# A change to a kernel

A Trainium2 kernel in raw Bass. Each change is traced through the code before it is run; then its result is given, and at the end why.

## The inputs

From the reference program:

~~~python
kernel_name = 'mk_seq_postln_d2_jaxref_r4_341c7e'
~~~

The reference program's inputs, by name, type and shape:

~~~text
L0_attn_x: float32 [4, 512, 512]
L0_attn_qk_w: float32 [512, 512]
L0_attn_vg_w: float32 [1024, 512]
L0_attn_o_w: float32 [512, 512]
L0_attn_a_w: float32 [16, 512]
L0_attn_b_w: float32 [16, 512]
L0_attn_b_bias: float32 [16]
L0_attn_beta_bias: float32 [16]
L0_attn_A_log: float32 [16]
L0_attn_dt_bias: float32 [16]
L0_attn_q_conv_w: float32 [256, 1, 4]
L0_attn_k_conv_w: float32 [256, 1, 4]
L0_attn_v_conv_w: float32 [512, 1, 4]
L0_ffn_gate_weight: float32 [8, 512]
L0_ffn_gate_up_weights: float32 [8, 704, 512]
L0_ffn_down_weights: float32 [8, 512, 352]
L0_ffn_shared_gate_up: float32 [1408, 512]
L0_ffn_shared_down: float32 [512, 704]
L1_attn_in_proj_w: float32 [2048, 512]
L1_attn_conv_w: float32 [1024, 4]
L1_attn_conv_b: float32 [1024]
L1_attn_x_proj_w: float32 [160, 1024]
L1_attn_dt_proj_w: float32 [1024, 128]
L1_attn_dt_proj_b: float32 [1024]
L1_attn_A_log: float32 [1024, 16]
L1_attn_D: float32 [1024]
L1_attn_out_proj_w: float32 [512, 1024]
L1_ffn_W_up: float32 [2048, 512]
L1_ffn_W_gate: float32 [2048, 512]
L1_ffn_W_down: float32 [512, 2048]
~~~

## The kernel

This version passes the check below. Parts that the changes do not touch are left out, as marked.

~~~python
from contextlib import ExitStack
import numpy as np
import concourse.bass as bass
from concourse import mybir
F32 = mybir.dt.float32
F32R = mybir.dt.float32r
U32 = mybir.dt.uint32
ALU = mybir.AluOpType
ACT = mybir.ActivationFunctionType
AX_X = mybir.AxisListType.X
ds = bass.ds
P = 128
B, T, D = 4, 512, 512
KT = D // P
# ... lines 15 to 26 left out
DI, NS, DTR = 1024, 16, 128
NDT = DI // P
# ... lines 29 to 42 left out
def build(nc, a, out):
    ctx = ExitStack()
    with ctx:
# ... lines 46 to 52 left out
        def rview(at, size, pat=None, **kw):
# ... lines 54 to 75 left out
        def view(at, size, pat=None, **kw):
# ... lines 77 to 117 left out
        c0 = [0]
# ... lines 119 to 134 left out
        mamd = const(NDT)
        malog = const(NDT * NS).rearrange("p (c n) -> p c n", c=NDT)
# ... lines 137 to 140 left out
        negA2 = sb("negA2", [P, NDT * NS])
# ... lines 142 to 144 left out
        psum = ctx.enter_context(nc.psum_tensor("psum", [P, 8, 512], F32))
# ... lines 146 to 150 left out
        names = """consts xload wload conv_mm first_ok conv_ok qs_ok vs_ok g_mm g_free g_out vt_out ab_mm gt_mm
        gt_a gt_d gt_row sq_ok nrm_mm std_ok rinv_ok bc_mm bc_used ab_used dch ach pch ini
        kx_ok g1_mm g_ev m_out m_in t_out t_in v_in pt_ok vb_ok
        kx2_ok qx_ok tx_ok ax_ok kt_mm kdx_ok ks_mm r_ok tr_mm vn_ok st_mm s_ok o_mm o_ok
        osq_ok ostd_ok on_ok o_out ol_in gl_in xl_in ot_mm on2 y_mm x_ok
# ... lines 156 to 162 stand in the diff
        s = {n: sem(n) for n in names}
        lnsq = tmpA[:]
        lnstd = dec[:, 0:2].rearrange("p a t -> p (a t)")
        lnrs = dec[:, 2:4].rearrange("p a t -> p (a t)")
        ot = view(17664, 2048, "p (t c) -> p t c", t=KT)
# ... lines 168 to 186 left out
        xpw = view(8192, NDT * (DTR + 2 * NS), "p (k m) -> p k m", k=NDT)
        dtw = view(9472, DI)
        cw = view(10496, 2048, "p (s w) -> p s w", s=2)
        xdt = view(12544, 512)
        bcs = view(13056, 512)
        xs = view(13568, 8192, "p (s c t) -> p s c t", s=2, c=NDT)
# ... lines 193 to 219 left out
        def ln_act(act, q):
            square_act(act, q)
            root_act(act, q)
        def square_act(act, q):
            act.wait_ge(s["ln_c"], q + 1)
            nc.scalar.activation(lnsq, x[:, :, (q % B) * T:(q % B + 1) * T], ACT.Square).then_inc(s["ln_sq"], 1)
        def root_act(act, q):
            act.wait_ge(s["ln_var"], q + 1)
            nc.scalar.activation(lnstd, psum[:, 7], ACT.Sqrt, bias=epsc[:, 1:2]).then_inc(s["ln_std"], 1)
        def ln_dve(dve, q):
            center_dve(dve, q)
            scale_dve(dve, q)
        def center_dve(dve, q):
            v = nc.vector
            xb = x[:, :, (q % B) * T:(q % B + 1) * T]
            dve.wait_ge(s["ln_mean"], q + 1)
            v.tensor_tensor(xb, xb, psum[:, 7].unsqueeze(1).broadcast_to([P, KT, T]), ALU.subtract).then_inc(s["ln_c"], 1)
        def scale_dve(dve, q):
            v = nc.vector
            xb = x[:, :, (q % B) * T:(q % B + 1) * T]
            dve.wait_ge(s["ln_std"], q + 1)
            v.reciprocal(lnrs, lnstd).then_inc(s["ln_c2"], 1)
            dve.wait_ge(s["ln_c2"], q + 1)
            v.tensor_tensor(xb, xb, lnrs.unsqueeze(1).broadcast_to([P, KT, T]), ALU.mult).then_inc(s["ln_done"], 1)
        def ln_pe(pe, q):
            mean_pe(pe, q)
            var_pe(pe, q)
        def mean_pe(pe, q):
            mm = nc.tensor.matmul
            pe.wait_ge(s["x_ok"], q + 1)
            xb = x[:, :, (q % B) * T:(q % B + 1) * T]
            for k in range(KT):
                ins = mm(psum[:, 7], onesd[:], xb[:, k], start=(k == 0), stop=(k == KT - 1))
            ins.then_inc(s["ln_mean"], 1)
        def var_pe(pe, q):
            mm = nc.tensor.matmul
            pe.wait_ge(s["ln_sq"], q + 1)
            for k in range(KT):
                ins = mm(psum[:, 7], onesd[:], lnsq[:, k], start=(k == 0), stop=(k == KT - 1))
            ins.then_inc(s["ln_var"], 1)
        block = ctx.enter_context(nc.Block())
        def moe_sync(sp):
# ... lines 262 to 265 left out
                        sp.wait_ge(s["f_gs"], n + 1)
                        sp.dma_start(gu[:, u], a["gu0"][ds(4 * g + u, 1)].rearrange("o p w -> p (o w)")).then_inc(s[f"f_gin{u}"], 16)
                        sp.wait_ge(s["f_ds"], n + 1)
                        sp.dma_start(dn[:, u], a["dn0"][ds(4 * g + u, 1)].rearrange("o p w -> p (o w)")).then_inc(s[f"f_din{u}"], 16)
# ... lines 270 to 281 stand in the diff
            sp.dma_start(dtw, a["dtw"]).then_inc(s["xw_in"], 16)
            def load(kind, b, i):
                n = slot_of(kind, b) + i
                sp.wait_ge(s["cw_used"], n + 1)
                src = a["inw"][:, i + 4 * (kind == "z")] if kind != "out" else a["outw"][:, i]
                sp.dma_start(cw[:, n % 2], src).then_inc(s[f"cw_in{n % 2}"], 16)
            def store_bc(b):
                sp.wait_ge(s["xd_ok"], 2 * b + 1)
                sp.dma_start(bc_scr[b], bcs[0:2 * NS]).then_inc(s["bc_out"], 16)
                sp.wait_ge(s["bc_out"], 16 * (b + 1))
            def fill_bc(f):
                if f >= 2:
                    sp.wait_ge(s["hc_ok"], 4 * (f - 1))
                for w in range(2):
                    n0 = w * NS + 2 * (f % 8)
                    sp.dma_start(BC[:, f % 2, w].rearrange("p n t -> p (n t)"),
                                 bc_scr[f // 16, n0:n0 + 2].rearrange("n t -> (n t)").partition_broadcast(P)
                                 ).then_inc(s[f"bc_in{f % 2}"], 16)
            for i in range(4):
                load("x", 0, i)
            store_bc(0)
# ... lines 303 to 317 stand in the diff
                    if ITS * b + it + 1 < ITS * B:
                        fill_bc(ITS * b + it + 1)
            for i in range(1, 4):
                load("z", B - 1, i)
            for i in range(4):
                load("out", B - 1, i)
# ... lines 324 to 333 left out
        def moe_pool(pool):
# ... lines 335 to 337 left out
            pool.sem_inc(s["f_m1"], 2)
            pool.sem_inc(s["f_act"], 2)
            with pool.Fori(0, B * NC0 // 2) as h:
                for u in range(2):
# ... lines 342 to 344 left out
                    nc.gpsimd.tensor_tensor(hm[:, u], hs[:, u], hu[:, u], ALU.mult).then_inc(s["f_m1"], 1)
# ... lines 346 to 348 left out
                    nc.gpsimd.tensor_tensor(ha[:, u], hm[:, u], hc[:, u], ALU.mult).then_inc(s["f_act"], 1)
        def scan_pool(pool):
            for b in range(B):
                for it in range(ITS):
                    h, f = it // 8, ITS * b + it
                    if it % 8 == 0:
                        pool.wait_ge(s["du_ok"], 2 * b + h + 1)
                    pool.wait_ge(s[f"bc_in{f % 2}"], 32 * (f // 2 + 1))
                    for q in range(4):
                        k, j = 4 * f + q, 4 * h + 2 * (q % 2)
                        pool.wait_ge(s["red_mm"], k + 1)
                        nc.gpsimd.tensor_tensor(dB[:, q], du[:, j:j + 2],
                                                BC[:, f % 2, 0, q // 2].unsqueeze(1).broadcast_to([P, 2, T]),
                                                ALU.mult).then_inc(s["db_ok"], 1)
        def ternary_pool(pool):
            pool.sem_inc(s["t_act"], 2)
            with pool.Fori(0, B * NC1 // 2) as h:
                for u in range(2):
# ... lines 367 to 370 left out
                    nc.gpsimd.tensor_tensor(ta[:, u], ts[:, u], tu[:, u], ALU.mult).then_inc(s["t_act"], 1)
        def route_act(act, b):
# ... lines 373 to 377 left out
            nc.scalar.copy(cbh[0:E, b], psum[0:E, 7]).then_inc(s["cb_ok"], 1)
        def moe_act(act):
            act.sem_inc(s["f_s"], 1)
            act.sem_inc(s["f_up"], 1)
            act.sem_inc(s["f_cb"], 1)
            def evac(n, u):
# ... lines 384 to 387 left out
                nc.scalar.copy(hu[:, u % 2], psum[:, 5]).then_inc(s["f_up"], 1)
                act.wait_ge(s["f_c"], n + 5)
                act.wait_ge(s["f_act"], n + 1)
                nc.scalar.copy(hc[:, u % 2], psum[:, 6]).then_inc(s["f_cb"], 1)
                act.wait_ge(s["f_act"], n + 3)
                act.wait_ge(s["f_du"], n + 3)
                nc.scalar.copy(hah[:, u % 2], ha[:, u % 2]).then_inc(s["f_hh"], 1)
            def round_x(b):
                if b >= 2:
                    act.wait_ge(s["y_mm"], B + b - 1)
                nc.scalar.copy(xh[:, b % 2], x[:, :, b * T:(b + 1) * T]).then_inc(s["xh_ok"], 1)
            act.wait_ge(s["ln_done"], B)
            round_x(0)
            for b in range(B):
                for u in range(4):
# ... lines 403 to 405 left out
                    if u == 2 and b:
                        ln_act(act, B + b - 1)
# ... lines 408 to 410 left out
            ln_act(act, 2 * B - 1)
        def scan_act(act):
            act.sem_inc(s["dt_ok"], 2)
# ... lines 414 to 417 left out
            def first_tap(b, c):
                act.wait_ge(s["c_mm"], NDT * b + c + 1)
                if b and c < 2:
                    act.wait_ge(s["sp_f"], 2 * b)
                if c >= 2:
                    act.wait_ge(s["c_sil"], NDT * b + c - 1)
                nc.scalar.activation(cacc[:, c % 2], psum[:, 4 + c % 2], ACT.Identity, scale=mamc[:, c, 3:4],
                                     bias=mamc[:, c, 4:5]).then_inc(s["c_first"], 1)
# ... lines 426 to 443 stand in the diff
                ch.link(nc.scalar.activation(spe, dt[:, b % 2, 4 * h:4 * h + 4].rearrange("p c t -> p (c t)"), ACT.Abs))
                nc.scalar.activation(spe, spe, ACT.Exp, scale=-1.0).then_inc(s["sp_a"], 1)
            def log_half(b, h):
                act.wait_ge(s["sp_d"], 2 * b + h + 1)
                nc.scalar.activation(spu, spu, ACT.Ln).then_inc(s["sp_a"], 1)
            def decays(b, it, q):
                h, k = it // 8, 4 * (ITS * b + it) + q
                if it % 8 == 0 and q == 0:
                    act.wait_ge(s["sp_f"], 2 * b + h + 1)
                act.wait_ge(s["sc"], 2 * k + 2)
                n = 2 * (it % 8) + q // 2
                for i in range(2):
                    j = 4 * h + 2 * (q % 2) + i
                    ins = nc.scalar.activation(dA[:, q % 2, i], dt[:, b % 2, j], ACT.Exp, scale=negA2[:, j * NS + n:j * NS + n + 1])
                ins.then_inc(s["da_ok"], 1)
            def sums_out(b, h):
                act.wait_ge(s["red_mm"], 4 + 4 * (ITS * b + 8 * h + 8))
                for i in range(4):
                    nc.scalar.copy(dt[:, b % 2, 4 * h + i], psum[:, i]).then_inc(s["ys_ok"], 1)
            for c in range(NDT + 1):
                if c < NDT:
# ... lines 465 to 509 stand in the diff
            act.sem_inc(s["t_up"], 1)
            act.wait_ge(s["ln_done"], 3 * B)
            for w in range(2):
                act.wait_ge(s["tw_in"], 16)
# ... lines 514 to 524 left out
            def evac(n, u):
# ... lines 526 to 532 left out
                nc.scalar.copy(tah[u], ta[:, u % 2]).then_inc(s["th_ok"], 1)
            for b in range(B):
# ... lines 535 to 537 left out
                nc.scalar.copy(txh, x[:, :, b * T:(b + 1) * T]).then_inc(s["xh_ok"], 1)
# ... lines 539 to 548 left out
        def route_dve(dve, b, ch):
# ... lines 550 to 565 left out
            v.tensor_tensor(r_m1, r_m0, r_inv.unsqueeze(2).broadcast_to([P, 4, E]), ALU.mult).then_inc(s["rt_d"], 1)
# ... lines 567 to 570 left out
        def residual_only(dve, q):
            xb = x[:, :, (q % B) * T:(q % B + 1) * T]
            dve.wait_ge(s["y_mm"], q + 1)
            nc.vector.tensor_tensor(xb, xb, psum[:, 0:4], ALU.add).then_inc(s["x_ok"], 1)
# ... lines 575 to 623 left out
        def residual_dve(dve, q):
            xb = x[:, :, (q % B) * T:(q % B + 1) * T]
            dve.wait_ge(s["y_mm"], q + 1)
            nc.vector.tensor_tensor(xb, xb, psum[:, 0:4], ALU.add).then_inc(s["x_ok"], 1)
            dve.wait_ge(s["x_ok"], q + 1)
            ln_dve(dve, q)
        def scan_dve(dve):
            v = nc.vector
            ch = Chain(dve, s["dch2"])
            dve.sem_inc(s["c_ok"], 2)
            dve.sem_inc(s["sc"], 4)
            def conv(b, c):
                dve.wait_ge(s["c_first"], NDT * b + c + 1)
                o, ps = cacc[:, c % 2], psum[:, 4 + c % 2]
                for j in (1, 2, 3):
                    ins = v.scalar_tensor_tensor(out=o[:, j:], in0=ps[:, 0:T - j], scalar=mamc[:, c, 3 - j:4 - j],
                                                 in1=o[:, j:], op0=ALU.mult, op1=ALU.add)
                    if j < 3:
                        ch.link(ins)
                ins.then_inc(s["c_ok"], 1)
            def log1p_parts(b, h):
                dve.wait_ge(s["sp_a"], 4 * b + 2 * h + 1)
                ch.link(v.tensor_scalar(spu, spe, 1.0, None, ALU.add))
                v.scalar_tensor_tensor(out=spe, in0=spu, scalar=-1.0, in1=spe, op0=ALU.add, op1=ALU.subtract).then_inc(s["sp_d"], 1)
            def softplus(b, h):
                d = dt[:, b % 2, 4 * h:4 * h + 4].rearrange("p c t -> p (c t)")
                dve.wait_ge(s["sp_d"], 2 * b + h + 1)
                dve.wait_ge(s["sp_a"], 4 * b + 2 * h + 2)
                ch.link(v.tensor_tensor(spu, spu, spe, ALU.subtract))
                v.scalar_tensor_tensor(out=d, in0=d, scalar=0.0, in1=spu, op0=ALU.max, op1=ALU.add).then_inc(s["sp_f"], 1)
            def times_dt(b, h):
                dve.wait_ge(s["sp_f"], 2 * b + h + 1)
                dve.wait_ge(s["c_sil"], NDT * b + 4 * h + 4)
                v.tensor_tensor(du[:, 4 * h:4 * h + 4], dt[:, b % 2, 4 * h:4 * h + 4], xs[:, b % 2, 4 * h:4 * h + 4],
                                ALU.mult).then_inc(s["du_ok"], 1)
            def scan(b, it, q):
                k = 4 * (ITS * b + it) + q
                dve.wait_ge(s["da_ok"], k + 1)
                dve.wait_ge(s["db_ok"], k + 1)
                for i in range(2):
                    v.tensor_tensor_scan(dB[:, q, i], dA[:, q % 2, i], dB[:, q, i], 0.0, ALU.mult, ALU.add).then_inc(s["sc"], 1)
                if k:
                    times_c(k - 1)
            def times_c(k):
                f, q = k // 4, k % 4
                if q == 0:
                    dve.wait_ge(s[f"bc_in{f % 2}"], 32 * (f // 2 + 1))
                dve.wait_ge(s["sc"], 4 + 2 * k + 2)
# ... lines 672 to 688 stand in the diff
                log1p_parts(0, h)
                softplus(0, h)
# ... lines 691 to 735 stand in the diff
            v = nc.vector
            ch = Chain(dve, s["dch3"])
            dve.wait_ge(s["sum_mm"], 1)
            ch.link(v.tensor_reduce(tsc[:, 6:9], psum[:, 7, 0:6].rearrange("p (w h) -> p w h", h=2), AX_X, ALU.add))
            ch.link(v.tensor_scalar(tsc[:, 6:9], tsc[:, 6:9], D / (F1 * D), EPS_T, ALU.mult, ALU.add))
            ch.link(v.tensor_scalar(tsc[:, 9:12], tsc[:, 6:9], -1.0, None, ALU.mult))
            ch.link(v.tensor_scalar(tsc[:, 12:15], tsc[:, 6:9], 0.5, None, ALU.mult))
            ch.link(v.tensor_scalar(tsc[:, 6:9], tsc[:, 6:9], -0.5, None, ALU.mult))
            dve.sem_inc(s["sc_ok"], 1)
# ... lines 745 to 751 left out
            dve.sem_inc(s["tq_ok"], 1)
# ... lines 753 to 755 left out
            def residual(b):
                q = 3 * B + b
                xb = x[:, :, b * T:(b + 1) * T]
                dve.wait_ge(s["y_mm"], q + 1)
                v.scalar_tensor_tensor(out=xb, in0=psum[:, 0:4], scalar=tsc[:, 11:12], in1=xb, op0=ALU.mult,
                                       op1=ALU.add).then_inc(s["x_ok"], 1)
# ... lines 762 to 776 left out
            dve.wait_ge(s["x_ok"], 4 * B)
# ... lines 778 to 790 left out
        def moe_pe(pe):
            mm = nc.tensor.matmul
            R = lambda v: v
            for b in range(B):
# ... lines 795 to 824 left out
                for u in range(4):
# ... lines 826 to 829 left out
                    if u == 1:
                        pe.wait_ge(s["x_ok"], B + b)
# ... lines 832 to 841 left out
                pe.drain().then_inc(s["y_mm"], 1)
            ln_pe(pe, 2 * B - 1)
        def scan_pe(pe):
            mm = nc.tensor.matmul
            pe.wait_ge(s["xw_in"], 32)
            def proj(kind, b, c, bank, done):
                n = slot_of(kind, b) + c // 2
                pe.wait_ge(s[f"cw_in{n % 2}"], 16 * (n // 2 + 1))
                for k in range(KT):
                    at = ((c % 2) * KT + k) * P
                    ins = mm(psum[:, bank], cw[:, n % 2, at:at + P], x[:, k, b * T:(b + 1) * T], start=(k == 0), stop=(k == KT - 1))
                ins.then_inc(s[done], 1)
                if c % 2:
                    pe.wait_ge(s[done], NDT * b + c + 1)
                    pe.sem_inc(s["cw_used"], 1)
            def x_tile(b, c):
                if b:
                    if c < 2:
                        pe.wait_ge(s["dt_ok"], 2 + NDT * b)
                        if b >= 2:
                            pe.wait_ge(s["z_ok"], NDT * (b - 1))
                else:
                    pe.wait_ge(s["ln_done"], B + 1)
# ... lines 865 to 884 stand in the diff
                h, k = it // 8, 4 * (ITS * b + it) + q
                n = 2 * (it % 8) + q // 2
                if n == 0 and (b or h):
                    pe.wait_ge(s["ys_ok"], 4 * (2 * b + h))
                pe.wait_ge(s["hc_ok"], k + 1)
                for i in range(2):
                    ins = mm(psum[:, 2 * (q % 2) + i], ident, dB[:, q, i], start=(n == 0), stop=(n == NS - 1))
                ins.then_inc(s["red_mm"], 1)
            def z_tile(b, c):
                if c < 2:
                    pe.wait_ge(s["dt_ok"], 2 + NDT * min(b + 2, B))
                else:
# ... lines 897 to 966 stand in the diff
        def ternary_pe(pe):
            mm = nc.tensor.matmul
            pe.wait_ge(s["ab_ok"], 6)
            mm(psum[:, 7, 0:6], onesd[:], tsc[:, 0:6], start=True, stop=True).then_inc(s["sum_mm"], 1)
            pe.wait_ge(s["tq_ok"], 1)
            R = lambda v: v
            for b in range(B):
# ... lines 974 to 981 left out
                for c in range(NC1):
# ... lines 983 to 990 left out
                    if c == 2:
                        pe.wait_ge(s["x_ok"], 3 * B + b)
# ... lines 993 to 1000 left out
                pe.drain().then_inc(s["y_mm"], 1)
# ... lines 1002 to 1052 left out
        def _(pool):
# ... lines 1054 to 1060 left out
            def expand(dst, src, i, done):
                nc.gpsimd.tensor_tensor(dst.rearrange("p l (h j) -> p l h j", h=8),
                                        src[:, :, ds(i * CH, CH)].unsqueeze(2).broadcast_to([P, TL, 8, CH]),
                                        bmask.unsqueeze(1).unsqueeze(3).broadcast_to([P, TL, 8, CH]),
                                        ALU.mult).then_inc(done, 1)
# ... lines 1066 to 1084 left out
        def _(act):
            ch = Chain(act, s["ach"])
            act.wait_ge(s["ini"], 4)
            act.sem_inc(s["o_ok"], 1)
            act.wait_ge(s["consts"], 16)
            act.sem_inc(s["g_free"], 2)
# ... lines 1091 to 1137 left out
            with act.Fori(0, NCH // 2) as half:
                for u in range(2):
                    c = 2 * half
                    act.wait_ge(s["tr_mm"], c + u + 1)
                    nc.scalar.copy(Vn[:, u], psum[:, 1, 0:256].rearrange("p (l v) -> p l v", l=TL)).then_inc(s["vn_ok"], 1)
# ... lines 1143 to 1161 left out
        def _(dve):
# ... lines 1163 to 1165 left out
            dve.sem_inc(s["conv_ok"], 2)
            dve.sem_inc(s["f_gs"], 4)
            dve.sem_inc(s["f_ds"], 4)
            dve.sem_inc(s["f_hl"], 2)
            dve.sem_inc(s["tl_ok"], 2)
            dve.sem_inc(s["bc_used"], 4)
            dve.sem_inc(s["ab_used"], 2)
            dve.sem_inc(s["g_ev"], 2)
            dve.sem_inc(s["kdx_ok"], 1)
            for b in range(B):
# ... lines 1176 to 1189 left out
                v.tensor_scalar(uu, e, 1.0, None, ALU.add).then_inc(s["gt_d"], 1)
# ... lines 1191 to 1194 left out
                v.scalar_tensor_tensor(out=tmpA[0:H, 0], in0=tmpA[0:H, 0], scalar=0.0, in1=ln, op0=ALU.max,
                                       op1=ALU.add).then_inc(s["gt_d"], 1)
# ... lines 1197 to 1199 left out
                for i in range(4):
                    dve.wait_ge(s["bc_mm"], 4 * b + i + 1)
                    dst = KQ[:, 1 - i // 2, (i % 2) * B + b]
                    v.scalar_tensor_tensor(out=dst, in0=qks[:, i], scalar=SCALE if i < 2 else 1.0,
                                           in1=psum[:, (i + 1) % 2], op0=ALU.mult, op1=ALU.mult).then_inc(s["bc_used"], 1)
                dve.wait_ge(s["bc_used"], 4 + 4 * (b + 1))
                for hg in range(HG):
# ... lines 1207 to 1225 left out
                    v.tensor_tensor(LTB[:, l], LTB[:, l], pb, ALU.mult).then_inc(s["ab_used"], 1)
            dve.wait_ge(s["ab_used"], 2 + 2 * B)
            with dve.Fori(0, NCH // 2) as half:
                for u in range(2):
# ... lines 1230 to 1233 left out
                    v.tensor_tensor(AT[:, :, ds((c + u) * CH, CH)], g[:, :, CH:2 * CH], LT[:, :, ds((c + u) * CH, CH)],
                                    ALU.mult).then_inc(s["g_ev"], 1)
# ... lines 1236 to 1245 left out
            dve.sem_inc(s["pt_ok"], 1)
# ... lines 1247 to 1249 left out
            def expand(dst, src, i, done):
                v.tensor_tensor(dst.rearrange("p l (h j) -> p l h j", h=8),
                                src[:, :, ds(i * CH, CH)].unsqueeze(2).broadcast_to([P, TL, 8, CH]),
                                bmask.unsqueeze(1).unsqueeze(3).broadcast_to([P, TL, 8, CH]), ALU.mult).then_inc(done, 1)
            v.memset(S[:, 0], 0.0).then_inc(s["s_ok"], 1)
            with dve.Fori(0, NCH // 2) as half:
                for u in range(2):
# ... lines 1257 to 1263 left out
                    v.tensor_tensor(R[:, u], p1, nbg[:, :, ds(i, 1)].broadcast_to([P, TL, DV]), ALU.mult).then_inc(s["dvx"], 1)
                    dve.wait_ge(s["dvx"], 2 * i + 1)
                    v.tensor_tensor(R[:, u], R[:, u], V[:, :, ds(i, 1), :].rearrange("p l o v -> p l (o v)"), ALU.add).then_inc(s["r_ok"], 1)
                    dve.wait_ge(s["kt_mm"], i + 1)
                    v.tensor_tensor(KDX[:, u], psum[:, 4:6].rearrange("p s (l m) -> p (s l) m", m=P),
                                    dcol[:, :, ds(i, 1)].broadcast_to([P, TL, P]), ALU.mult).then_inc(s["kdx_ok"], 1)
                    dve.wait_ge(s["s_ok"], i + 1)
                    v.tensor_tensor(S1, S[:, u], gC[:, :, ds(i, 1)].broadcast_to([P, TL, DV]), ALU.mult).then_inc(s["dvx"], 1)
                    dve.wait_ge(s["dvx"], 2 * i + 2)
                    dve.wait_ge(s["st_mm"], i + 1)
                    v.tensor_tensor(S[:, 1 - u], S1, psum[:, 2, 0:256].rearrange("p (l v) -> p l v", l=TL),
                                    ALU.add).then_inc(s["s_ok"], 1)
            dve.wait_ge(s["osq_ok"], 1)
            dve.wait_ge(s["s_ok"], 1 + NCH)
            v.tensor_reduce(tmpA[:, 0, 0:256].rearrange("p (l c) -> p l c", l=TL), osq, AX_X, ALU.add).then_inc(s["ostd_ok"], 1)
            dve.wait_ge(s["ostd_ok"], 2)
            ch.link(v.reciprocal(tmpA[:, 2, 0:256], tmpA[:, 1, 0:256]))
            v.tensor_tensor(O, O, tmpA[:, 2, 0:256].rearrange("p (l c) -> p l c", l=TL).unsqueeze(3).broadcast_to([P, TL, NCH, DV]),
                            ALU.mult).then_inc(s["on_ok"], 1)
            dve.wait_ge(s["xl_in"], 32)
            for b in range(B):
                dve.wait_ge(s["ol_in"], 32 * (b + 1))
                for j in range(4):
                    dve.wait_ge(s["ot_mm"], 4 * b + j + 1)
                    v.tensor_tensor(on[:, j], psum[:, 4 + j % 2], gl[:, j], ALU.mult).then_inc(s["on2"], 1)
                xb = x[:, :, b * T:(b + 1) * T]
                dve.wait_ge(s["y_mm"], b + 1)
                v.tensor_tensor(xb, xb, psum[:, 0:4], ALU.add).then_inc(s["x_ok"], 1)
                dve.wait_ge(s["x_ok"], b + 1)
# ... lines 1293 to 1302 left out
        def _(pe):
# ... lines 1304 to 1306 left out
            pe.sem_inc(s["g1_mm"], 2)
            pe.sem_inc(s["o_mm"], 2)
            if STAGE >= 2:
                pe.sem_inc(s["f_c"], 4)
                pe.sem_inc(s["f_du"], 4)
                pe.sem_inc(s["cw_used"], 2)
                pe.sem_inc(s["red_mm"], 4)
                pe.sem_inc(s["t_dn"], 4)
            for b in range(B):
                pe.wait_ge(s["xload"], 64)
                xb = xin[:, :, b * T:(b + 1) * T]
# ... lines 1318 to 1394 left out
            for b in range(B):
# ... lines 1396 to 1404 left out
                if b:
                    pe.wait_ge(s["x_ok"], b)
# ... lines 1407 to 1409 left out
                ins.then_inc(s["y_mm"], 1)
# ... lines 1411 to 1421 left out
def kernel(**inp):
# ... lines 1423 to 1429 left out
    def lhs(w):
        return np.ascontiguousarray(w.T.reshape(w.shape[1] // P, P, w.shape[0]).transpose(1, 0, 2))
# ... lines 1432 to 1447 left out
    conv = np.concatenate([g["L0_attn_q_conv_w"], g["L0_attn_k_conv_w"], g["L0_attn_v_conv_w"]])[:, 0]
# ... lines 1449 to 1454 left out
    mamd = g["L1_attn_D"].reshape(NDT, P).T
    malog = g["L1_attn_A_log"].reshape(NDT, P, NS).transpose(1, 0, 2)
    cst = np.concatenate([flat(np.ascontiguousarray(v)) for v in (
        np.eye(P, dtype=f), selk, selkT, delta, smask, bmask, dl16, iota8, convw, hp,
# ... lines 1459 to 1469 left out
    gate = np.zeros((rows_all, D), f)
    up = np.zeros((rows_all, D), f)
    down = np.zeros((rows_all, D), f)
    gate[:E * FE] = gu_w[:, :FE].reshape(E * FE, D)
    up[:E * FE] = gu_w[:, FE:].reshape(E * FE, D)
    down[:E * FE] = g["L0_ffn_down_weights"].transpose(0, 2, 1).reshape(E * FE, D)
    gate[E * FE:E * FE + fs] = sh[:fs]
    up[E * FE:E * FE + fs] = sh[fs:]
    down[E * FE:E * FE + fs] = g["L0_ffn_shared_down"].T
    def gate_up(gt, upw, n):
        t = np.stack([gt.reshape(n, P, KT, P), upw.reshape(n, P, KT, P)])
        return t.transpose(1, 4, 3, 0, 2)
    gu0 = np.zeros((NC0, P, GUW), f)
    gu0[:, :, :2 * D] = gate_up(gate, up, NC0).reshape(NC0, P, 2 * D)
    own = np.minimum(np.arange(rows_all) // FE, E).reshape(NC0, P)
    for e in range(E + 1):
        gu0[:, e, 2 * D:] = own == e
    wu, wg, wd = g["L1_ffn_W_up"], g["L1_ffn_W_gate"], g["L1_ffn_W_down"]
    gu1 = np.stack([wu.reshape(NC1, P, KT, P), wg.reshape(NC1, P, KT, P)]).transpose(4, 1, 0, 3, 2).reshape(P, -1)
    dn1 = np.ascontiguousarray(wd.T).reshape(NC1, P, D).transpose(1, 0, 2).reshape(P, -1)
    arrays.update({
# ... lines 1491 to 1497 stand in the diff
        "dn1": dn1,
    })
    nc = bacc.Bacc("TRN2", target_bir_lowering=False, num_devices=1)
    arrays = {n: np.ascontiguousarray(v) for n, v in arrays.items()}
    aps = {n: nc.dram_tensor(f"in_{n}", v.shape, mybir.dt.from_np(v.dtype), kind="ExternalInput").ap()
           for n, v in arrays.items()}
    out = nc.dram_tensor("out_x", (P, KT, NTOK), F32, kind="ExternalOutput").ap()
# ... lines 1505 to 1507 left out
    return np.ascontiguousarray(y.transpose(2, 1, 0)).reshape(B, T, D)
~~~

## The check

Each version is built for the chip and then run in the instruction-level simulator with its race detector on. The run must end, and the outputs must be finite and agree with the reference within bounds. A version can fail by a data race, a semaphore race, a deadlock, NaN or inf, wrong values, a read of memory that it has not written, or a refusal by the build. The simulator fills memory that was never written with NaN and refuses most reads of bytes that still belong to an earlier tile. The race detector takes semaphore waits and drains, with what follows from them, as order. Queue order serves between TensorE's matmuls and transposes, except in the row-tile case below; on another engine it does not order a compute instruction's write after an earlier compute instruction's read, whatever the distance. It also counts as data races, when nothing orders them, two engines on one PSUM bank and 32-partition quadrant, reads included; two matmuls from different row tiles of one tiling mode into one bank and quadrant; and two Pool instructions in which different Q7 cores both read or both write the same 16 partitions, the cores being counted from each operand's start partition. A wait on an engine's compute instruction covers its earlier compute instructions. Most reads of SBUF or PSUM bytes last written under another tensor's name are refused, padding included.

## Change 1, to the kernel above

~~~diff
--- before.py
+++ after.py
@@ -156,7 +156,7 @@
         ln_mean ln_c ln_c2 ln_sq ln_var ln_std ln_done out_done dvx
         lg_mm rt_d rt_a rt_ok rt_mm cb_ok ci
         f_gu f_du f_g f_u f_c f_s f_up f_cb f_m1 f_act
-        xw_in cw_used c_mm c_first c_ok c_sil xp_mm xd_ok bc_out dt_mm dt_ok sp_a sp_d sp_f du_ok half_mm half_ok
+        xw_in cw_used c_mm c_first c_ok c_sil xp_mm xd_ok bc_out dt_mm dt_ok sp_a sp_d sp_f du_ok out_mm res_ok
         da_ok db_ok sc hc_ok red_mm ys_ok y_ok z_mm z_ok
         f_gh f_gs f_dh f_ds f_hh f_hl xh_ok xl_ok cl_ok tw_in tdw_in th_ok tl_ok ab_ok sum_mm sc_ok tq_ok t_g t_u t_s t_up t_act t_dn pool_steps ach2 dch2 dch3""".split()
         names += [f"f_gin{i}" for i in range(4)] + [f"f_din{i}" for i in range(4)] + ["cw_in0", "cw_in1"] + [f"bc_in{q}" for q in range(2)]
@@ -270,12 +270,14 @@
             if STAGE == 2:
                 sp.wait_ge(s["ln_done"], 2 * B)
                 sp.dma_start(out, x).then_inc(s["out_done"], 16)
+        OUT_BANK = (7, 4, 7, 6)
         ITS = 2 * NS // 2
         def slot_of(kind, b):
             if kind == "x":
-                return 12 * b - 8 if b else 0
-            z = 8 + 12 * b - 4 * (b == B - 1)
-            return z if kind == "z" else z + 4
+                return 12 * b - 12 if b >= 2 else 4 * b
+            if kind == "z":
+                return 8 + 12 * b - 4 * (b == B - 1)
+            return 16 + 12 * b - 4 * (b == B - 2) - 8 * (b == B - 1)
         def scan_sync(sp):
             sp.wait_ge(s["y_mm"], 2 * B)
             sp.dma_start(xpw, a["xpw"]).then_inc(s["xw_in"], 16)
@@ -303,15 +305,13 @@
             fill_bc(0)
             for b in range(B):
                 for it in range(ITS):
-                    if it == 7 and b + 1 < B:
-                        load("x", b + 1, 0)
-                    if it in (9, 10, 11) and b + 1 < B:
-                        load("x", b + 1, it - 8)
                     if b and it < 3:
                         load("z", b - 1, it + 1)
-                    if b and 3 <= it < 7:
-                        load("out", b - 1, it - 3)
-                    if it == 13 and b + 1 < B:
+                    if 3 <= it < 7 and b + 1 < B:
+                        load("x", b + 1, it - 3)
+                    if b and it in (7, 8, 10, 11):
+                        load("out", b - 1, it - 7 - (it >= 10))
+                    if it == 12 and b + 1 < B:
                         store_bc(b + 1)
                     if it == 15:
                         load("z", b, 0)
@@ -426,18 +426,23 @@
             def silu(b, c):
                 act.wait_ge(s["c_ok"], 2 + NDT * b + c + 1)
                 if b >= 2:
-                    act.wait_ge(s["y_mm"], 2 * B + b - 1)
+                    act.wait_ge(s["z_ok"], NDT * (b - 2) + c + 1)
                 nc.scalar.activation(xs[:, b % 2, c], cacc[:, c % 2], ACT.Silu).then_inc(s["c_sil"], 1)
-            def x_out(b):
-                act.wait_ge(s["xp_mm"], b + 1)
+            def bc_out(b):
+                act.wait_ge(s["xp_mm"], 2 * b + 1)
                 if b:
                     act.wait_ge(s["bc_out"], 16 * b)
-                nc.scalar.copy(bcs[0:2 * NS], psum[0:2 * NS, 7]).then_inc(s["xd_ok"], 1)
+                nc.scalar.copy(bcs[0:2 * NS], psum[0:2 * NS, 6]).then_inc(s["xd_ok"], 1)
+            def xdt_out(b):
+                act.wait_ge(s["xp_mm"], 2 * b + 2)
                 nc.scalar.copy(xdt, psum[:, 6]).then_inc(s["xd_ok"], 1)
-            def dt_half(b, h):
-                for c in range(4 * h, 4 * h + 4):
+            def dt_in(b, c0):
+                for c in (c0, c0 + 1):
                     act.wait_ge(s["dt_mm"], NDT * b + c + 1)
+                    if b >= 2 and c == 0:
+                        act.wait_ge(s["y_mm"], 2 * B + b - 1)
                     nc.scalar.activation(dt[:, b % 2, c], psum[:, 4 + c % 2], ACT.Identity, bias=dtb2[:, c:c + 1]).then_inc(s["dt_ok"], 1)
+            def exp_half(b, h):
                 act.wait_ge(s["dt_ok"], 2 + NDT * b + 4 * h + 4)
                 if b or h:
                     act.wait_ge(s["sp_f"], 2 * b + h)
@@ -465,45 +470,53 @@
                     first_tap(0, c)
                 if c:
                     silu(0, c - 1)
-            x_out(0)
+            bc_out(0)
+            xdt_out(0)
             for h in range(2):
-                dt_half(0, h)
+                dt_in(0, 4 * h)
+                dt_in(0, 4 * h + 2)
+                exp_half(0, h)
                 log_half(0, h)
             for b in range(B):
-                q3, nx = 2 * B + b - 1, b + 1 if b + 1 < B else None
-                for it in range(ITS):
-                    decays(b, it, 0)
-                    decays(b, it, 1)
-                    if it == 0 and b:
-                        sums_out(b - 1, 1)
-                    if it == 8:
+                nx = b + 1 if b + 1 < B else None
+                for i in range(4 * ITS):
+                    decays(b, i // 4, i % 4)
+                    if b:
+                        if i == 1:
+                            dt_in(b, 6)
+                            exp_half(b, 1)
+                        if i == 2:
+                            sums_out(b - 1, 1)
+                        if i == 5:
+                            log_half(b, 1)
+                    if i == 34:
                         sums_out(b, 0)
-                    if it == 9 and b:
-                        root_act(act, q3)
+                    if b >= 2:
+                        if i == 23:
+                            square_act(act, 2 * B + b - 2)
+                        if i == 28:
+                            root_act(act, 2 * B + b - 2)
                     if nx:
-                        if it == 9:
-                            silu(nx, 0)
-                        if 10 <= it <= 13:
-                            silu(nx, 2 * it - 19)
-                        if 10 <= it <= 12:
-                            first_tap(nx, 2 * it - 18)
-                        if it >= 14:
-                            dt_half(nx, it - 14)
-                    decays(b, it, 2)
-                    if it == 8 and b:
-                        square_act(act, q3)
-                    if nx:
-                        if it in (8, 9):
-                            first_tap(nx, it - 8)
-                        if 10 <= it <= 12:
-                            silu(nx, 2 * it - 18)
-                            first_tap(nx, 2 * it - 17)
-                        if it == 13:
-                            x_out(nx)
-                        if it >= 14:
-                            log_half(nx, it - 14)
-                    decays(b, it, 3)
+                        c = (i - 22) // 2
+                        if i % 2 == 0 and 0 <= c < NDT:
+                            first_tap(nx, c)
+                        c = (i - 25) // 2
+                        if i % 2 and 0 <= c < NDT:
+                            silu(nx, c)
+                        if i == 47:
+                            bc_out(nx)
+                        if i == 51:
+                            xdt_out(nx)
+                        if i == 56:
+                            dt_in(nx, 0)
+                        if i == 57:
+                            dt_in(nx, 2)
+                            exp_half(nx, 0)
+                        if i == 62:
+                            log_half(nx, 0)
+                            dt_in(nx, 4)
             sums_out(B - 1, 1)
+            ln_act(act, 3 * B - 2)
             ln_act(act, 3 * B - 1)
         def ternary_act(act):
             act.sem_inc(s["t_s"], 1)
@@ -672,17 +685,20 @@
                 v.tensor_tensor(dB[:, q], dB[:, q], BC[:, f % 2, 1, q // 2].unsqueeze(1).broadcast_to([P, 2, T]),
                                 ALU.mult).then_inc(s["hc_ok"], 1)
             def gate(b, c):
-                xc = xs[:, b % 2, c]
+                xc, yc = xs[:, b % 2, c], dt[:, b % 2, c]
                 dve.wait_ge(s["ys_ok"], NDT * b + c + 1)
-                v.scalar_tensor_tensor(out=xc, in0=xc, scalar=mamd[:, c:c + 1], in1=dt[:, b % 2, c], op0=ALU.mult,
+                v.scalar_tensor_tensor(out=yc, in0=xc, scalar=mamd[:, c:c + 1], in1=yc, op0=ALU.mult,
                                        op1=ALU.add).then_inc(s["y_ok"], 1)
                 dve.wait_ge(s["y_ok"], NDT * b + c + 1)
                 dve.wait_ge(s["z_mm"], NDT * b + c + 1)
-                v.tensor_tensor(xc, xc, psum[:, 4 + c % 2], ALU.mult).then_inc(s["z_ok"], 1)
-            def residual_half(b, m):
-                xb = x[:, 2 * m:2 * m + 2, b * T:(b + 1) * T]
-                dve.wait_ge(s["half_mm"], 2 * b + m + 1)
-                v.tensor_tensor(xb, xb, psum[:, 6:8], ALU.add).then_inc(s["half_ok" if m == 0 else "x_ok"], 1)
+                v.tensor_tensor(yc, yc, psum[:, 4 + c % 2], ALU.mult).then_inc(s["z_ok"], 1)
+            def residual_tile(b, m):
+                xb = x[:, m, b * T:(b + 1) * T]
+                if m < 3:
+                    dve.wait_ge(s["out_mm"], 3 * b + m + 1)
+                else:
+                    dve.wait_ge(s["y_mm"], 2 * B + b + 1)
+                v.tensor_tensor(xb, xb, psum[:, OUT_BANK[m]], ALU.add).then_inc(s["res_ok" if m < 3 else "x_ok"], 1)
             for c in range(NDT):
                 conv(0, c)
             for h in range(2):
@@ -691,45 +707,40 @@
             times_dt(0, 0)
             times_dt(0, 1)
             for b in range(B):
-                q3, nx = 2 * B + b - 1, b + 1 if b + 1 < B else None
-                for it in range(ITS):
-                    scan(b, it, 0)
-                    scan(b, it, 1)
+                nx = b + 1 if b + 1 < B else None
+                for i in range(4 * ITS):
+                    scan(b, i // 4, i % 4)
                     if b:
-                        if it == 0:
+                        if i == 2:
+                            log1p_parts(b, 1)
+                        if i == 6:
+                            softplus(b, 1)
+                        if i == 8:
                             times_dt(b, 1)
-                        if it < 4:
-                            gate(b - 1, 2 * it)
-                        if it == 8:
-                            center_dve(dve, q3)
-                        if it == 9:
-                            scale_dve(dve, q3)
+                        if i % 2 and 5 <= i < 5 + 2 * NDT:
+                            gate(b - 1, i // 2 - 2)
+                        if i in (38, 42, 53, 56):
+                            residual_tile(b - 1, (38, 42, 53, 56).index(i))
+                    if b >= 2:
+                        if i == 19:
+                            center_dve(dve, 2 * B + b - 2)
+                        if i == 28:
+                            scale_dve(dve, 2 * B + b - 2)
                     if nx:
-                        if 10 <= it <= 12:
-                            conv(nx, 2 * it - 18)
-                        if it >= 14:
-                            log1p_parts(nx, it - 14)
-                    scan(b, it, 2)
-                    scan(b, it, 3)
-                    if b:
-                        if it < 4:
-                            gate(b - 1, 2 * it + 1)
-                        if it in (5, 7):
-                            residual_half(b - 1, (it - 5) // 2)
-                    if nx:
-                        if it in (8, 9):
-                            conv(nx, it - 8)
-                        if 10 <= it <= 12:
-                            conv(nx, 2 * it - 17)
-                        if it >= 14:
-                            softplus(nx, it - 14)
-                        if it == 15:
+                        if i % 2 and 21 <= i < 21 + 2 * NDT:
+                            conv(nx, (i - 21) // 2)
+                        if i == 58:
+                            log1p_parts(nx, 0)
+                        if i == 61:
+                            softplus(nx, 0)
+                        if i == 63:
                             times_dt(nx, 0)
             times_c(4 * ITS * B - 1)
             for c in range(NDT):
                 gate(B - 1, c)
-            residual_half(B - 1, 0)
-            residual_half(B - 1, 1)
+            ln_dve(dve, 3 * B - 2)
+            for m in range(KT):
+                residual_tile(B - 1, m)
             dve.wait_ge(s["x_ok"], 3 * B)
             ln_dve(dve, 3 * B - 1)
         def ternary_dve(dve):
@@ -865,20 +876,30 @@
                 pe.wait_ge(s["c_ok"], NDT * b + c + 1)
                 pe.wait_ge(s["ln_done"], B + b + 1)
                 proj("x", b, c, 4 + c % 2, "c_mm")
-            def x_proj(b, k):
-                pe.wait_ge(s["c_sil"], NDT * b + k + 1)
-                if b and k == 0:
-                    pe.wait_ge(s["xd_ok"], 2 * b)
-                    if b >= 2:
-                        pe.wait_ge(s["ln_std"], 2 * B + b - 1)
-                mm(psum[0:2 * NS, 7], xpw[:, k, DTR:], xs[:, b % 2, k], start=(k == 0), stop=(k == NDT - 1))
-                ins = mm(psum[:, 6], xpw[:, k, 0:DTR], xs[:, b % 2, k], start=(k == 0), stop=(k == NDT - 1))
-                if k == NDT - 1:
+            def bc_part(b, h):
+                if h == 0:
+                    pe.wait_ge(s["c_sil"], NDT * (b + 1))
+                    if b:
+                        pe.wait_ge(s["xd_ok"], 2 * b)
+                    if b >= 3:
+                        pe.wait_ge(s["x_ok"], 2 * B + b - 2)
+                for k in range(4 * h, 4 * h + 4):
+                    ins = mm(psum[0:2 * NS, 6], xpw[:, k, DTR:], xs[:, b % 2, k], start=(k == 0), stop=(k == NDT - 1))
+                if h:
                     ins.then_inc(s["xp_mm"], 1)
-            def dt_half(b, h):
+            def xdt_part(b, h):
+                if h == 0:
+                    pe.wait_ge(s["xd_ok"], 2 * b + 1)
+                for k in range(4 * h, 4 * h + 4):
+                    ins = mm(psum[:, 6], xpw[:, k, 0:DTR], xs[:, b % 2, k], start=(k == 0), stop=(k == NDT - 1))
+                if h:
+                    ins.then_inc(s["xp_mm"], 1)
+            def dt_tiles(b, c0):
                 pe.wait_ge(s["xd_ok"], 2 * b + 2)
                 pe.wait_ge(s["c_ok"], 2 + NDT * (b + 1))
-                for c in range(4 * h, 4 * h + 4):
+                if b >= 2:
+                    pe.wait_ge(s["res_ok"], 3 * (b - 2) + 2)
+                for c in (c0, c0 + 1):
                     pe.wait_ge(s["dt_ok"], NDT * b + c + 1)
                     mm(psum[:, 4 + c % 2], dtw[:, c * P:(c + 1) * P], xdt, start=True, stop=True).then_inc(s["dt_mm"], 1)
             def sums(b, it, q):
@@ -897,70 +918,60 @@
                     pe.wait_ge(s["z_ok"], NDT * b + c - 1)
                 proj("z", b, c, 4 + c % 2, "z_mm")
             def output(b, m, h):
-                n = slot_of("out", b) + 2 * m + h
-                pe.wait_ge(s["z_ok"], NDT * b + 4 * h + 4)
-                pe.wait_ge(s[f"cw_in{n % 2}"], 16 * (n // 2 + 1))
+                n = slot_of("out", b) + m
                 if h == 0:
-                    if m:
-                        pe.wait_ge(s["half_ok"], b + 1)
-                    else:
-                        pe.wait_ge(s["xd_ok"], 2 * min(b + 2, B))
-                for k in range(4):
-                    for i in range(2):
-                        at = k * 2 * P + i * P
-                        ins = mm(psum[:, 6 + i], cw[:, n % 2, at:at + P], xs[:, b % 2, 4 * h + k],
-                                 start=(h + k == 0), stop=(h == 1 and k == 3))
-                ins.then_inc(s["cw_used"], 1)
+                    pe.wait_ge(s["z_ok"], NDT * (b + 1))
+                    pe.wait_ge(s[f"cw_in{n % 2}"], 16 * (n // 2 + 1))
+                    if m == 0 and b:
+                        pe.wait_ge(s["ln_std"], 2 * B + b)
+                    if m == 1 and b + 2 < B:
+                        pe.wait_ge(s["c_ok"], 2 + NDT * (b + 3))
+                    if m == 2:
+                        pe.wait_ge(s["res_ok"], 3 * b + 1)
+                    if m == 3:
+                        pe.wait_ge(s["xd_ok"], 2 * min(b + 3, B))
+                for k in range(4 * h, 4 * h + 4):
+                    ins = mm(psum[:, OUT_BANK[m]], cw[:, n % 2, k * P:(k + 1) * P], dt[:, b % 2, k],
+                             start=(k == 0), stop=(k == NDT - 1))
                 if h:
-                    pe.drain().then_inc(s["half_mm"], 1)
-                    if m:
-                        pe.wait_ge(s["half_mm"], 2 * b + 2)
-                        pe.sem_inc(s["y_mm"], 1)
+                    ins.then_inc(s["cw_used"], 1)
+                    pe.drain().then_inc(s["out_mm" if m < 3 else "y_mm"], 1)
             for c in range(NDT):
                 x_tile(0, c)
-                if c >= 2:
-                    x_proj(0, c - 2)
-            x_proj(0, 6)
-            x_proj(0, 7)
-            dt_half(0, 0)
-            dt_half(0, 1)
-            for b in range(B):
-                q3, nx = 2 * B + b - 1, b + 1 if b + 1 < B else None
-                for it in range(ITS):
+            for part in (bc_part, xdt_part):
+                part(0, 0)
+                part(0, 1)
+            for c in range(0, NDT, 2):
+                dt_tiles(0, c)
+            out_at = (32, 34, 36, 38, 48, 49, 50, 51)
+            for b in range(B):
+                nx = b + 1 if b + 1 < B else None
+                for i in range(4 * ITS):
+                    sums(b, i // 4, i % 4)
                     if b:
-                        if it < 4:
-                            z_tile(b - 1, 2 * it)
-                        if 4 <= it < 8:
-                            output(b - 1, (it - 4) // 2, it % 2)
-                        if it == 8:
-                            mean_pe(pe, q3)
-                        if it == 9:
-                            var_pe(pe, q3)
+                        if i % 2 and i < 2 * NDT:
+                            z_tile(b - 1, i // 2)
+                        if i in out_at:
+                            o = out_at.index(i)
+                            output(b - 1, o // 2, o % 2)
+                    if b >= 2:
+                        if i == 15:
+                            mean_pe(pe, 2 * B + b - 2)
+                        if i == 22:
+                            var_pe(pe, 2 * B + b - 2)
                     if nx:
-                        if 10 <= it <= 12:
-                            x_tile(nx, 2 * it - 18)
-                            x_proj(nx, 2 * it - 20)
-                        if it == 13:
-                            x_proj(nx, 6)
-                        if it >= 14:
-                            dt_half(nx, it - 14)
-                    sums(b, it, 0)
-                    sums(b, it, 1)
-                    if b and it < 4:
-                        z_tile(b - 1, 2 * it + 1)
-                    if nx:
-                        if it in (8, 9):
-                            x_tile(nx, it - 8)
-                        if 10 <= it <= 12:
-                            x_tile(nx, 2 * it - 17)
-                            x_proj(nx, 2 * it - 19)
-                        if it == 13:
-                            x_proj(nx, 7)
-                    sums(b, it, 2)
-                    sums(b, it, 3)
+                        if i % 2 == 0 and 16 <= i < 16 + 2 * NDT:
+                            x_tile(nx, i // 2 - 8)
+                        if i in (40, 42):
+                            bc_part(nx, (i - 40) // 2)
+                        if i in (44, 46):
+                            xdt_part(nx, (i - 44) // 2)
+                        if i in (52, 54, 57, 61):
+                            dt_tiles(nx, 2 * (52, 54, 57, 61).index(i))
             for c in range(NDT):
                 z_tile(B - 1, c)
-            for m in range(2):
+            ln_pe(pe, 3 * B - 2)
+            for m in range(KT):
                 for h in range(2):
                     output(B - 1, m, h)
             ln_pe(pe, 3 * B - 1)
@@ -1491,7 +1502,7 @@
         "gu0": gu0,
         "dn0": down.reshape(NC0, P, D),
         "inw": tiles(g["L1_attn_in_proj_w"]).reshape(P, 8, 1024),
-        "outw": lhs(g["L1_attn_out_proj_w"]).reshape(P, 2, 4, 2, 2 * P).transpose(0, 3, 1, 2, 4).reshape(P, 4, 1024),
+        "outw": lhs(g["L1_attn_out_proj_w"]).reshape(P, NDT, KT, P).transpose(0, 2, 1, 3).reshape(P, KT, 1024),
         "xpw": lhs(g["L1_attn_x_proj_w"]),
         "dtw": lhs(g["L1_attn_dt_proj_w"]).reshape(P, DI),
         "gu1": gu1,
~~~

### Trace

1. Hunks in order.
 - Names: `half_mm half_ok` become `out_mm res_ok`.
 - `OUT_BANK = (7, 4, 7, 6)` and new `slot_of`.
 - Sync: x loads at it 3–6, out loads at it 7, 8, 10, 11, `store_bc` at it 12.
 - ACT: `silu` waits on z_ok, `x_out` splits into `bc_out`/`xdt_out` (both bank 6), `dt_half` splits into `dt_in`/`exp_half`, and there is a new schedule over i = 0..63.
 - DVE: `gate` writes dt instead of xs, `residual_tile` works per m, new schedule.
 - PE: `bc_part`, `xdt_part`, `dt_tiles`, per-m `output` reading dt, LN one batch later.
 - Host: `outw` layout.

2. Do the slots match the order of use? x = 0, 4, 12, 24; z = 8, 20, 32, 40; out = 16, 28, 36, 44.
 - Sync issues x0, x1, z0, x2, out0, z1, x3, out1, z2, out2, z3, out3, which is 0..47 without a gap.
 - PE in batch b runs z(b-1) at odd i<16, x(b+1) at even 16..30, out(b-1) from 32. The sequence is the same.

3. Can a load block Sync so that BC starves? Load n needs `cw_used` n+1 with 2 preset, so slot n-2 must be used.
 - Batch 2: n=22 at it 1 needs slot 20, z tile 1, PE i=3. `sums(3)` needs `times_c(3)` inside scan 4 (it 1), whose BC was filled at it 0.
 - n=24 at it 3 needs PE i=11, so scan 12, filled at it 2.
 - The out loads of batch 1 (n=16..19) need PE i=26, 30, 34, 38 at it 7, 8, 10, 11. Scan 31 belongs to it 7, already filled.
 - `store_bc` at it 12 needs ACT i=47. it 12 itself was filled at it 11. No cycle.

4. Leads between engines: decays k needs scan k-2 (`sc` 2k+2, preset 4); pool k needs sums k-4 (`red_mm` preset 4); sums k needs scan k+1. The forward-looking waits are tested against these.
 - DVE conv c at 21+2c waits ACT first_tap at 22+2c, which needs scan 20+2c: done. Its x_tile is PE 16+2c.
 - PE x_tile 0 at 16 waits gate 7 at DVE 19; scan 19 needs sums 15: done.
 - PE var at 22 waits ACT square at 23; scan 21 needs sums 17: done.
 - PE xdt_part at 44 waits ACT `bc_out` at 47; scan 45 needs sums 41: done.
 - PE output m=3 at 50 waits ACT 51; scan 49 needs sums 45: done.
 - PE dt_tiles(6) at 61 waits dt_in(4) at ACT 62; scan 60 needs sums 56. `log_half` there needs DVE 58, already past.
 - PE sums at i=0 waits `ys_ok` from ACT i=2, which needs scan 0. Sums at 32 waits ACT 34, which needs scan 32 and so sums 28.
 - DVE softplus at 61 waits ACT 62, which needs scan 60.
 None closes a loop.

5. Bank 6: bc, then xdt, then output m=3.
 - `xdt_part` waits `xd_ok` 2b+1, after the bc copy. Output m=3 waits `xd_ok` 2·min(b+3,B): for output(0) in batch 1 that is 6, both copies of batch 2.
 - The next bc_part(3), in batch 2, waits `x_ok` 2B+1, residual 0. bc_part(2) has no earlier output.
 - output(3,3) follows `z_ok` 32, issued by DVE after residual 2.

6. Bank 7: LN and outputs 0 and 2.
 - mean_pe(2B+b-2) waits `x_ok` 2B+b-1, so residual b-2 has read m=2.
 - output(b,0) waits `ln_std` 2B+b, which ACT raises after reading the variance. DVE's centering read precedes that through ln_c and ln_sq.
 - m=2 waits `res_ok` 3b+1, exactly the m=0 residual.
 - In the tail ln_pe(3B-2) precedes output(3,0), and the wait 3B-1 is met by that LN.

7. Bank 4: x, dt, z and output 1.
 - output(b,1) waits `c_ok` 2+8(b+3): all convolutions of batch b+2 are out. For b=2 and 3, the z reads are covered by `z_ok`.
 - dt_tiles(2), in batch 1, waits `res_ok` 2: tile 1 of residual 0 is read.
 - Residual (2,1) in batch 3 against z_tile(3,0): there is no direct wait, but the last sums waits `hc_ok` of a later DVE instruction, which covers the read.
 - z tiles 0 and 1 wait for every dt evacuation of the running batch.

8. Does reuse of dt race? y of batch b now lives in dt[b%2] until PE output finishes. dt_in(b+2) waits `y_mm` 2B+b+1 at c==0, raised after the drain of output(b,3); later tiles follow on ACT. For b+2=2 this is 9, reached at PE 51 of batch 1, before ACT 56. dt[1] has no older y at nx=1. sums_out(b,0) overwrites dt half 0 after `red_mm`, which follows the scans and so the decays that read it.

9. xs and the softplus buffers. silu(b,c) for b≥2 waits `z_ok` 8(b-2)+c+1, so the gate has read that tile; output no longer reads xs. The PE projections that read the old xs were waited on by ACT through `xp_mm`. exp_half(b,1) waits `sp_f` 2b+1; first_tap(nx, c<2) waits `sp_f` 2nx, met at DVE 6. The aliasing of spe, spu, cacc and dt is left out; the LN scratch is live only alongside x convolution work, as it was in the removed schedule.

10. xdt and bcs: the copy into xdt at ACT 51 follows ACT's own `dt_mm` waits for every older reader. bcs is guarded by `bc_out` 16·b. `store_bc` waits `xd_ok` 2b+1, which is the bc copy, still first.

11. Values: `outw` becomes [P, m, k, 128]; `cw[:, n % 2, k * P:(k + 1) * P]` picks block k of slot m, and `x[:, m]` takes bank OUT_BANK[m]. The product (y + D·xs)·z is the same formula in another buffer. start/stop run over k=0..7, with the interleaved sums in banks 0–3, so no `first_mm` clears another group.

12. LN counts: q=8 and 9 run in batches 2 and 3, 10 and 11 in the tail, the same order on PE, ACT and DVE. `x_ok` gains one per batch, at m=3, after the other three. out_mm gets 3 per batch, res_ok likewise.

13. Legality: residual and gate keep one PSUM input. dt is now a matmul operand; its declared dtype is left out, and x, xs and cw are used the same way. The number of semaphores is unchanged.

14. Weighing: the riskiest new access is dt_in overwriting y while PE may read it, closed by `act.wait_ge(s["y_mm"], 2 * B + b - 1)`. The remaining doubt is unseen aliasing and dt's dtype. The forecast is a pass.

Verdict before the run: it passes the check (chance of passing: 82 in 100).

### Result

The version passed the check.

## Why change 1 passed

A near version deadlocked:

~~~text
DeadlockException: Deadlock detected!
simulate(): machine quiescent with 50 timeline(s) still parked — deadlock:
  core 0 I-10777: parked on SemWait { wait: SyncWait { sync_type: semaphore, id: 199, ant_name: Some("dt_ok"), wait_mode: sem_ge_imm, wait_value: Some(15), wait_reg: None }, receive_overhead_ns: 29 }
  core 0 I-2673: parked on SemWait { wait: SyncWait { sync_type: semaphore, id: 208, ant_name: Some("sc"), wait_mode: sem_ge_imm, wait_value: Some(132), wait_reg: None }, receive_overhead_ns: 8 }
[cut]
~~~

From that version to this one (the hunks that bear on the fault; 4 others are left out):

~~~diff
--- before.py
+++ after.py
@@ -437,10 +437,11 @@
                 act.wait_ge(s["xp_mm"], 2 * b + 2)
                 nc.scalar.copy(xdt, psum[:, 6]).then_inc(s["xd_ok"], 1)
-            def dt_half(b, h):
-                for c in range(4 * h, 4 * h + 4):
+            def dt_in(b, c0):
+                for c in (c0, c0 + 1):
                     act.wait_ge(s["dt_mm"], NDT * b + c + 1)
                     if b >= 2 and c == 0:
                         act.wait_ge(s["y_mm"], 2 * B + b - 1)
                     nc.scalar.activation(dt[:, b % 2, c], psum[:, 4 + c % 2], ACT.Identity, bias=dtb2[:, c:c + 1]).then_inc(s["dt_ok"], 1)
+            def exp_half(b, h):
                 act.wait_ge(s["dt_ok"], 2 + NDT * b + 4 * h + 4)
                 if b or h:
@@ -481,5 +484,6 @@
                     if b:
                         if i == 1:
-                            dt_half(b, 1)
+                            dt_in(b, 6)
+                            exp_half(b, 1)
                         if i == 2:
                             sums_out(b - 1, 1)
@@ -504,8 +508,12 @@
                         if i == 51:
                             xdt_out(nx)
+                        if i == 56:
+                            dt_in(nx, 0)
                         if i == 57:
-                            dt_half(nx, 0)
+                            dt_in(nx, 2)
+                            exp_half(nx, 0)
                         if i == 62:
                             log_half(nx, 0)
+                            dt_in(nx, 4)
             sums_out(B - 1, 1)
             ln_act(act, 3 * B - 2)
@@ -887,10 +895,10 @@
                 if h:
                     ins.then_inc(s["xp_mm"], 1)
-            def dt_half(b, h):
+            def dt_tiles(b, c0):
                 pe.wait_ge(s["xd_ok"], 2 * b + 2)
                 pe.wait_ge(s["c_ok"], 2 + NDT * (b + 1))
                 if b >= 2:
                     pe.wait_ge(s["res_ok"], 3 * (b - 2) + 2)
-                for c in range(4 * h, 4 * h + 4):
+                for c in (c0, c0 + 1):
                     pe.wait_ge(s["dt_ok"], NDT * b + c + 1)
                     mm(psum[:, 4 + c % 2], dtw[:, c * P:(c + 1) * P], xdt, start=True, stop=True).then_inc(s["dt_mm"], 1)
@@ -957,6 +967,6 @@
                         if i in (44, 46):
                             xdt_part(nx, (i - 44) // 2)
-                        if i in (53, 58):
-                            dt_half(nx, (i - 53) // 5)
+                        if i in (52, 54, 57, 61):
+                            dt_tiles(nx, 2 * (52, 54, 57, 61).index(i))
             for c in range(NDT):
                 z_tile(B - 1, c)
~~~

The easiest place to break is dt evacuation across the batch boundary. `pe.wait_ge(s["dt_ok"], NDT * b + c + 1)`, with the preset of 2, makes dt tile c wait until ACT has evacuated tile c-2.

The near version's message gives both ends. PE ran `dt_half(nx, 1)` at i=58. For batch 1, tile 6, that needs `dt_ok` 15: 13 evacuations, so tile 4. ACT evacuated tile 4 only in `dt_half(b, 1)` at i=1 of the next batch, after its decays with k=65. Those wait for `sc` 132, which less the preset of 4 means scans 0 to 63. Scan 63 needs Pool product 63. With the `red_mm` preset of 4, that needs sums 59, which stand behind PE's wait. The cycle closes. The ids are not labelled by engine. In the printed lines only PE's tile 6 waits for `dt_ok` 15. `times_c(63)` on DVE also waits for `sc` 132, but DVE reaches it only after its own scan 63, which is held here, so the parked `sc` wait is that of ACT's decays.

Here `dt_in(nx, 4)` runs at ACT i=62. PE's last pair, at i=61, needs that evacuation; ACT gets there after scan 60, hence sums 56, already issued. Tiles 6 and 7 remain for `dt_in(b, 6)` at i=1, and no later dt matmul in the old batch waits for them. The rule comes from the code's semaphore counts, confirmed by the message.

The trace in hindsight. The forecast was right. Step 4 decided it: its line "PE dt_tiles(6) at 61 waits dt_in(4) at ACT 62; scan 60 needs sums 56" names the very link on which the near version stopped, and the recount agrees. Its leads also recount: decays k need scan k-2, Pool k needs sums k-4, sums k needs scan k+1. One clause is too strong: step 9 has the LN scratch live only alongside x convolution work, but LN 9 in batch 3 and LNs 10 and 11 in the tail run with no convolution left. Step 9 left the aliasing of spe, spu, cacc and dt to unprinted lines, and step 13 did so for dt's declared dtype; the pass settles both for this check. Nothing here was run on a chip.

To carry over. When matmuls and their evacuations are spread over a software-pipelined loop, take each wait to its increment's loop index, subtract the presets, and check that the evacuating engine can get there without work queued behind the waiting one, above all where the increment falls in the next batch.
